# A change to a kernel

A Trainium2 kernel in raw Bass. Each change is traced through the code before it is run; then its result is given, and at the end why.

## The inputs

From the reference program:

~~~python
kernel_name = 'mk_seq_postln_d1_jaxref_r8_7b13cb'
~~~

The reference program's inputs, by name, type and shape:

~~~text
L0_attn_hidden_states: float32 [4, 512, 512]
L0_attn_Wq: float32 [512, 512]
L0_attn_Wk: float32 [128, 512]
L0_attn_Wv: float32 [128, 512]
L0_attn_Wo: float32 [512, 512]
L0_ffn_w1: float32 [1792, 512]
L0_ffn_mean_w1: float32 [1792, 512]
L0_ffn_w2: float32 [512, 1792]
L0_ffn_mean_w2: float32 [512, 1792]
L0_ffn_w3: float32 [1792, 512]
L0_ffn_mean_w3: float32 [1792, 512]
~~~

## The kernel

This version passes the check below. Parts that the changes do not touch are left out, as marked.

~~~python
from contextlib import ExitStack
import numpy as np
import concourse.bass as bass
from concourse import mybir
F32 = mybir.dt.float32
F32R = mybir.dt.float32r
BF16 = mybir.dt.bfloat16
ALU = mybir.AluOpType
ACT = mybir.ActivationFunctionType
AX_X = mybir.AxisListType.X
P = 128
B, S, D = 4, 512, 512
NH, NKV, HD = 32, 8, 16
GH = NH // NKV
F = 1792
KT = D // P
QT = S // P
NT = F // P
SCALE = float(HD) ** -0.5
EPS = 1e-5
MASKED = -3.0e38
ROWS = 6 * HD
Q_PARTS = (0, 0, 1, 1, 0, 2)
K_PARTS = (0, 1, 0, 1, 2, 0)
U1 = [(0, 0, 4), (1, 0, 2), (1, 2, 2)] + [(t, h, 1) for t in (2, 3) for h in range(GH)]
U2 = [(t, h, 1) for t in (0, 1) for h in range(GH)] + [(2, 0, 2), (2, 2, 2), (3, 0, 4)]
NU = len(U1)
LAST2 = [max(n for n, u in enumerate(U2) if u[0] == t) for t in range(QT)]
LAG = 2
NCO = NT
V_TILE, K_TILE = 5, 4
PROJECT = {0: (V_TILE, "cur"), 1: (2, "cur"), 2: (3, "cur"), 4: (0, "nxt"), 5: (K_TILE, "nxt"), 6: (1, "nxt")}
PROJECT_AT = (3, 5, 7, 8)
TURN = {1: 0, 3: 1}
ROPES = {1: 3, 2: 4, 4: 5, 5: 6, 6: 7}
SPLIT_X = {(2, 10): (0, 1), (3, 9): (2,), (3, 10): (3,)}
FIRST = ((K_TILE, 0), (0, 1), (1, 2))
N_ROPE = 5
OUT_STEP = 4
# ... lines 40 to 54 left out
    def __init__(self, b, prev, cur, nxt):
        self.b, self.prev, self.cur, self.nxt = b, prev, cur, nxt
        self.uses = uses(prev, cur, nxt)
        first, full = len(uses(False, True, True)), len(uses(True, True, True))
        if prev and cur and nxt:
            self.g0, self.parity = b * full + (len(FIRST) + first - full), (len(FIRST) + first) % 2
        else:
            self.g0 = len(FIRST) + (first + 2 * full if prev else 0) + (0 if cur else len(uses(True, True, False)))
            self.parity = self.g0 % 2
        assert full % 2 == 0
    def has(self, who):
        return {"prev": self.prev, "cur": self.cur, "nxt": self.nxt}[who]
    def use(self, what, st):
        n = self.uses.get((what, st))
        return None if n is None else (self.g0 + n, (self.parity + n) % 2)
    def behind(self, st, lag):
        g = st - lag
        if g >= 0:
            return (self.b * NKV + g, g) if self.cur else None
        return (self.b * NKV + g, g + NKV) if self.prev else None
    def tile(self, st, lag):
        g = self.behind(st, lag)
        if g is None or g[1] % 2 == 0:
            return None
        d = st - lag
        j = (d - 1) // 2
        return (self.b * KT + j, j % KT, self.b + j // KT)
def split_tile(sec, st):
    k = {0: 0, 1: 1, 3: 2, 4: 3}.get(st)
    return None if k is None or not sec.prev else ((sec.b - 1) * KT + k, k)
class Run:
    def __init__(self, eng, section):
        self.eng, self.section = eng, section
BANKS_P1, BANK_P2, BANK_O, BANK_G = (0, 1, 5), 2, 4, 6
def hold(eng, semaphore, value, passed):
    eng.wait_ge(semaphore, value)
    if not isinstance(value, int):
        eng.sem_inc(passed, 1)
def layer(nc, xt, x, wqkv, wo, wall, cos, sin, ident, identf, mask, out):
    with ExitStack() as top:
        def sem(name):
            return top.enter_context(nc.semaphore(name))
# ... lines 97 to 115 left out
        p1_free = sem("p1_free")
        max_split = sem("max_split")
        max_part = sem("max_part")
        max_in = sem("max_in")
        p2_done = sem("p2_done")
# ... lines 121 to 143 left out
        t_high = sem("t_high")
        t_out = sem("t_out")
# ... lines 146 to 148 left out
        w_out = sem("w_out")
        gu_done = sem("gu_done")
        sig_out = sem("sig_out")
        h_out = sem("h_out")
        y_done = sem("y_done")
        y_free = sem("y_free")
        fchain = sem("fchain")
        var2_out = sem("var2_out")
        std2_out = sem("std2_out")
        shift2_out = sem("shift2_out")
        normed = sem("normed")
        normed_late = sem("normed_late")
        stored = sem("stored")
        passed = sem("passed")
        PS = top.enter_context(nc.psum_tensor("PS", [P, 8, 512], F32))
        y = top.enter_context(nc.sbuf_tensor("y", [P, B * QT, D], F32))
        idf = top.enter_context(nc.sbuf_tensor("idf", [P, P], F32))
        asum = top.enter_context(nc.sbuf_tensor("asum", [P, 3, NCO], F32))
        csum = top.enter_context(nc.sbuf_tensor("csum", [P, 4], F32))
        coef = top.enter_context(nc.sbuf_tensor("coef", [P, 4], F32))
        onesf = top.enter_context(nc.sbuf_tensor("onesf", [P, P], F32))
        bnst = top.enter_context(nc.sbuf_tensor("bnst", [P, QT, 6], F32))
        mv = top.enter_context(nc.sbuf_tensor("mv", [P, QT, 2], F32))
        sd = top.enter_context(nc.sbuf_tensor("sd", [P, QT], F32))
        mean = top.enter_context(nc.sbuf_tensor("mean", [P, QT], F32))
        shift = top.enter_context(nc.sbuf_tensor("shift", [P, QT], F32))
        rs = top.enter_context(nc.sbuf_tensor("rs", [P, QT], F32))
        BANK_Y = 4
        PAIRS = NT // 2
        UNITS = 2 * B
        def turn_bank(n):
            return n % 2 + (2 if n >= (B - 1) * KT else 0)
        o_dram = nc.dram_tensor("o_dram", (KT, 2 * GH, 2 * HD, S), F32, kind="Internal").ap()
        inv_dram = nc.dram_tensor("inv_dram", (KT, 2 * GH, S), F32, kind="Internal").ap()
        k_dram = nc.dram_tensor("k_dram", (3, HD, NKV, S), BF16, kind="Internal").ap()
        with ExitStack() as ctx:
            def sb(name, shape, dt):
                return ctx.enter_context(nc.sbuf_tensor(name, shape, dt))
            NC = NH * HD + 2 * NKV * HD
            NM = 3 * GH * QT
            woH, woL = sb("woH", [P, KT, D], F32R), sb("woL", [P, KT, D], F32R)
            idb, mk = sb("idb", [P, P], BF16), sb("mk", [P, P], BF16)
            Oe = sb("Oe", [P, S], F32)
            Oc = sb("Oc", [P, KT, S], F32)
            den, inv = sb("den", [P, 2 * GH * S // P], F32), sb("inv", [P, 2 * GH * S // P], F32)
            Inv = sb("Inv", [P, S], F32)
            OH, OL = sb("OH", [P, KT, S], F32R), sb("OL", [P, KT, S], F32R)
            negM = sb("negM", [P, 2, GH, QT], F32)
            negR = sb("negR", [P, GH, QT], F32)
            mp_all = sb("mp", [P, P], BF16)
            mp = mp_all[:, 0:NM].rearrange("p (a h t) -> p a h t", a=3, h=GH)
            mT = sb("mT", [NM, P], BF16)
            with ExitStack() as first:
                def sb1(name, shape, dt):
                    return first.enter_context(nc.sbuf_tensor(name, shape, dt))
                wqH, wqL = sb1("wqH", [P, KT, NC], F32R), sb1("wqL", [P, KT, NC], F32R)
                xH, xL = sb1("xH", [P, KT, S], F32R), sb1("xL", [P, KT, S], F32R)
                xraw = sb1("xraw", [P, 2, S], F32)
                cs, sn = sb1("cs", [P, S], F32), sb1("sn", [P, S], F32)
                vT = sb1("vT", [P, S], F32)
                rp = sb1("rp", [P, 2, S], F32)
                co = sb1("co", [P, 2, 2, 512], F32)
                parts = sb1("parts", [P, 3, S], BF16)
                Qs, Ks = sb1("Qs", [P, NH, S], BF16), sb1("Ks", [P, NKV, S], BF16)
                Pt = sb1("Pt", [P, 2, GH, S], F32)
                V = sb1("V", [P, QT, NKV, 2 * HD], F32)
            XH, XL = sb("XH", [P, KT, B, S], F32R), sb("XL", [P, KT, B, S], F32R)
            Wr, WH, WL = [], [], []
            for i in range(2):
                Wr.append(sb(f"Wr{i}", [P, 3, 2, 512], F32))
                WH.append(sb(f"WH{i}", [P, 3, 512], F32R))
                WL.append(sb(f"WL{i}", [P, 3, 512], F32R))
            sg = sb("sg", [P, 2, S], F32)
            hH, hL = sb("hH", [P, 2, S], F32R), sb("hL", [P, 2, S], F32R)
            hb, hf = sb("hb", [P, S], F32), sb("hf", [P, S], F32)
            raw = Qs[:].rearrange("p h s -> p (h s)").bitcast(F32)
            Q0 = NH * S // 2 - KT * (NC + D)
            raw_q = raw[:, Q0:Q0 + KT * NC].rearrange("p (k n) -> p k n", k=KT)
            raw_o = raw[:, Q0 + KT * NC:].rearrange("p (k n) -> p k n", k=KT)
            def g_bank(parity):
                return PS[:, BANK_G + parity, :]
            def sections(run):
                run.section(Section(0, False, True, True))
                for b in range(1, B - 1):
                    run.section(Section(b, True, True, True))
                run.section(Section(B - 1, True, True, False))
                run.section(Section(B, True, False, False))
            with nc.Block() as block:
                @block.sync
                def _(sp):
                    for k in range(KT):
                        if k < 2:
                            sp.dma_start(xraw[:, k], xt[0, :, k, :]).then_inc(xt_in[k], 16)
                        sp.dma_start(raw_q[:, k], wqkv[:, k]).then_inc(wq_in[k], 16)
                    for k in range(2, KT):
                        sp.wait_ge(xsplit, k - 1)
                        sp.dma_start(xraw[:, k % 2, :], xt[0, :, k, :]).then_inc(xt_in[k % 2], 16)
                    for dst, src in ((cs[:], cos), (sn[:], sin), (idb[:], ident), (mk[:], mask), (idf[:], identf),
                                     (raw_o, wo)):
                        sp.dma_start(dst, src).then_inc(raw_in, 16)
                    def load(i, par):
                        for t in range(3):
                            sp.dma_start(Wr[par][:, t], wall[t, i]).then_inc(w_in[par], 16)
                    def load_xt(b, k):
                        hold(sp, xsplit, b * KT + k - 1, passed)
                        sp.dma_start(xraw[:, k % 2, :], xt[b, :, k, :]).then_inc(xt_in[k % 2], 16)
                    def load_co(b, c):
                        hold(sp, co_abs, b * NCO + c + 1, passed)
                        sp.dma_start(co[:, c % 2], wall[b, c]).then_inc(co_in[c % 2], 16)
                    def stack_q(i, r, part, done):
                        hold(sp, done, r + 1, passed)
                        for n in range(6):
                            if Q_PARTS[n] == part:
                                sp.dma_start(Qs[HD * n:HD * (n + 1), 8 * i:8 * i + 8, :],
                                             parts[:, part, :]).then_inc(q_in[i], 16)
                    def keep_k(r, part, done):
                        hold(sp, done, r + 1, passed)
                        sp.dma_start(k_dram[part], parts[:, part, :]).then_inc(k_kept, 16)
                    def stack_k(b, half):
                        hold(sp, k_kept, b * 48, passed)
                        h = slice(4 * half, 4 * half + 4)
                        for n in range(6):
                            sp.dma_start(Ks[HD * n:HD * (n + 1), h, :], k_dram[K_PARTS[n], :, h, :]).then_inc(k_in[half], 16)
                    def stacks(tile, b, r, part):
                        done = (hi_out, mid_out, lo_out)[part]
                        if tile == K_TILE and isinstance(r, int) and r == 0:
                            sp.wait_ge(done, 1)
                            for n in range(6):
                                if K_PARTS[n] == part:
                                    sp.dma_start(Ks[HD * n:HD * (n + 1), :, :], parts[:, part, :]).then_inc(k_in[0], 16)
                        elif tile == K_TILE:
                            keep_k(r, part, done)
# ... lines 281 to 284 left out
                    def section(sec):
                        b = sec.b
                        for st in range(NKV):
                            if not sec.cur and st == 0:
                                sp.wait_ge(p2_done, (B * NKV - 2) * NU)
                                load(0, 0)
                            if sec.nxt and st < NCO // 2:
# ... lines 292 to 315 left out
                            if m:
                                hold(sp, g_free, m[0] + 3, passed)
                                h = GH * sec.behind(st, 1)[1]
                                sp.dma_start(Qs[ROWS:ROWS + 3, h:h + GH, :], mT[:]).then_inc(max_in, 16)
                            t = sec.tile(st, 4)
                            if t:
# ... lines 322 to 330 left out
                            t = sec.tile(st, 3)
# ... lines 332 to 342 left out
                            t = sec.tile(st, 4)
                            if t:
                                hold(sp, o_norm, t[0] + 1, passed)
                                hold(sp, inv_kept, t[0] * 16 + 16, passed)
                                sp.dma_start(Inv[:], inv_dram[t[1]].unsqueeze(1).broadcast_to([2 * GH, HD, S])
                                             ).then_inc(inv_in, 16)
                            if not sec.cur and st == 4:
# ... lines 350 to 361 left out
                    for n in range(2):
                        for done, count, t in ((normed, (B - 1) * QT, n), (normed_late, 0, n + 2)):
                            sp.wait_ge(done, count + n + 1)
                            sp.dma_start(out[B - 1, :, t, :], y[:, (B - 1) * QT + t, :]).then_inc(stored, 16)
                    sp.wait_ge(stored, (B - 1 + QT) * 16)
                @block.gpsimd
                def _(pool):
                    def weight_diff(it, par):
                        pool.wait_ge(w_in[par], (it + 1) * 48)
                        for t in range(3):
                            w = Wr[par][:, t]
                            pool.tensor_tensor(w[:, 0], w[:, 0], w[:, 1], ALU.subtract).then_inc(w_diff, 1)
                    def split_max(g):
                        m = negM[:, g[1] % 2]
                        hold(pool, max_in, g[0] * 16 + 16, passed)
                        hold(pool, p1_free, g[0] * NU + NU + 3, passed)
                        pool.tensor_copy(mp[:, 0], m).then_inc(max_part, 1)
                        pool.wait_ge(max_part, g[0] * 3 + 1)
                        pool.tensor_tensor(negR[:], m, mp[:, 0], ALU.subtract).then_inc(max_part, 1)
                        hold(pool, max_part, g[0] * 3 + 2, passed)
                        pool.tensor_copy(mp[:, 1], negR[:]).then_inc(max_part, 1)
                        pool.wait_ge(max_part, g[0] * 3 + 3)
                        pool.tensor_tensor(mp[:, 2], negR[:], mp[:, 1], ALU.subtract).then_inc(max_split, 1)
                    def rope_add(r, n):
                        pool.wait_ge(g_free, n + 3)
                        pool.tensor_tensor(rp[:, 0], rp[:, 0], rp[:, 1], ALU.add).then_inc(added, 1)
                    def remainder(r):
                        pool.wait_ge(hi_out, r + 1)
                        pool.tensor_tensor(rp[:, 1], rp[:, 0], parts[:, 0], ALU.subtract).then_inc(rest, 1)
                    def low(r):
                        pool.wait_ge(mid_out, r + 1)
                        pool.tensor_tensor(parts[:, 2], rp[:, 1], parts[:, 1], ALU.subtract).then_inc(lo_out, 1)
                    def split_x(b, k):
                        pool.wait_ge(xhigh, b * KT + k + 1)
                        pool.tensor_tensor(xL[:, k], xraw[:, k % 2], xH[:, k].bitcast(F32), ALU.subtract
                                           ).then_inc(xsplit, 1)
                    def diff(b, c):
                        pool.wait_ge(co_in[c % 2], (b * (NCO // 2) + c // 2 + 1) * 16)
                        pool.tensor_tensor(co[:, c % 2, 0], co[:, c % 2, 0], co[:, c % 2, 1],
                                           ALU.subtract).then_inc(co_diff, 1)
                    def section(sec):
                        b = sec.b
                        for st in range(NKV):
# ... lines 405 to 415 left out
                            t = sec.tile(st, 5)
# ... lines 417 to 426 left out
                            if t:
                                pool.wait_ge(o_high, t[0] + 1)
                                pool.tensor_tensor(OL[:, t[1]], Oc[:, t[1]], OH[:, t[1]].bitcast(F32), ALU.subtract
                                                   ).then_inc(o_split, 1)
                            if sec.nxt and st in (2, 3):
# ... lines 432 to 435 left out
                        if sec.prev:
                            pool.wait_ge(std_out, b)
                            pool.tensor_tensor(shift[:], mean[:], rs[:], ALU.mult).then_inc(shift_out, 1)
                    for k in range(KT):
                        split_x(0, k)
# ... lines 441 to 444 left out
                    for b in range(B):
                        pool.wait_ge(std2_out, b + 1)
                        pool.tensor_tensor(shift[:], mean[:], rs[:], ALU.mult).then_inc(shift2_out, 1)
                @block.scalar
                def _(act):
                    def sign(n3, par, t):
                        act.wait_ge(w_diff, n3 + t + 1)
                        act.activation(Wr[par][:, t, 0], Wr[par][:, t, 0], ACT.Sign).then_inc(w_sign, 1)
                    def sigmoid(n, par):
                        act.wait_ge(gu_done, n * 2 + 1)
                        act.wait_ge(h_out, n + 1)
                        act.activation(sg[:, par], PS[:, 2 * par, :], ACT.Sigmoid).then_inc(sig_out, 1)
                    def std(b):
                        act.wait_ge(var2_out, b + 1)
                        act.activation(rs[:], sd[:], ACT.Sqrt).then_inc(std2_out, 1)
                        act.wait_ge(shift2_out, b + 1)
                        for t in range(QT if b < B - 1 else 2):
                            yt = y[:, b * QT + t, :]
                            act.activation(yt, yt, ACT.Identity, bias=shift[:, t:t + 1], scale=rs[:, t:t + 1]
                                           ).then_inc(normed, 1)
                    def pair(it, first, last):
                        for u in range(UNITS):
                            i, b = u // B, u % B
# ... lines 468 to 477 left out
                    def turned_high(n):
                        act.wait_ge(t_done, n + 1)
                        act.activation(XH[:, n % KT, n // KT, :], PS[:, turn_bank(n), :], ACT.Copy).then_inc(t_high, 1)
                    def begin_ffn():
                        sigmoid(0, 0)
                        sigmoid(1, 1)
                    def high(r):
                        act.wait_ge(added, r + 1)
                        act.activation(parts[:, 0], rp[:, 0], ACT.Copy).then_inc(hi_out, 1)
                    def middle(r):
                        act.wait_ge(rest, r + 1)
                        act.activation(parts[:, 1], rp[:, 1], ACT.Copy).then_inc(mid_out, 1)
                    def exp_unit(g, n):
                        t, h, m = U2[n]
                        w = S - P * t
                        act.wait_ge(p2_done, g[0] * NU + n + 1)
                        if h == 0:
                            act.wait_ge(pv_done, g[0] * QT + t + 1)
                        act.activation(Pt[:, t % 2, h:h + m, P * t:S],
                                       PS[:, BANK_P2 + (g[1] * NU + n) % 2, 0:m * w].rearrange("p (m w) -> p m w", m=m),
                                       ACT.Exp, scale=SCALE).then_inc(exped, 1)
                    def o_copy(g):
                        act.wait_ge(pv_done, g[0] * QT + QT + 2)
                        act.wait_ge(o_kept, g[0] * 16 + 16)
                        act.activation(Oe[:], PS[:, BANK_O, :], ACT.Copy).then_inc(o_out, 1)
                    def abs_sum(b, c):
                        act.wait_ge(co_diff, b * NCO + c + 1)
                        act.activation(co[:, c % 2, 1], co[:, c % 2, 0], ACT.Abs,
                                       accum_out=asum[:, b, c:c + 1]).then_inc(co_abs, 1)
                    def section(sec):
                        b = sec.b
                        for st in range(NKV):
# ... lines 510 to 513 left out
                            for n in range(NU):
# ... lines 515 to 530 left out
                                if n == 7 and st == 7 and sec.prev:
                                    act.wait_ge(var_out, b)
                                    act.activation(rs[:], sd[:], ACT.Sqrt).then_inc(std_out, 1)
                                if not sec.cur and st < 2 and n in (2, 4, 6, 8):
                                    turned_high(4 * st + n // 2 - 1)
# ... lines 536 to 569 left out
                def _(dve):
                    flinks = [0, 0]
                    def flink(ins):
                        ins.then_inc(fchain, 1)
                        flinks[1] += 1
                        return flinks[0] + flinks[1]
                    def weights(n3, par, t):
                        dve.wait_ge(w_sign, n3 + t + 1)
                        w = Wr[par][:, t]
                        a = flink(dve.scalar_tensor_tensor(out=w[:, 0], in0=w[:, 0], scalar=coef[:, t:t + 1],
                                                          in1=w[:, 1], op0=ALU.mult, op1=ALU.add))
                        dve.wait_ge(fchain, a)
                        a = flink(dve.tensor_copy(WH[par][:, t], w[:, 0]))
                        dve.wait_ge(fchain, a)
                        dve.tensor_tensor(WL[par][:, t], w[:, 0], WH[par][:, t].bitcast(F32),
                                          ALU.subtract).then_inc(w_out, 1)
                    def silu(n, par):
                        dve.wait_ge(sig_out, n + 1)
                        a = flink(dve.tensor_tensor(hb[:], PS[:, 2 * par, :], sg[:, par], ALU.mult))
                        dve.wait_ge(fchain, a)
                        dve.wait_ge(gu_done, n * 2 + 2)
                        a = flink(dve.tensor_tensor(hf[:], PS[:, 2 * par + 1, :], hb[:], ALU.mult))
                        dve.wait_ge(fchain, a)
                        a = flink(dve.tensor_copy(hH[:, par], hf[:]))
                        dve.wait_ge(fchain, a)
                        dve.tensor_tensor(hL[:, par], hf[:], hH[:, par].bitcast(F32), ALU.subtract).then_inc(h_out, 1)
                    def accumulate(n, b):
                        for t in range(QT):
                            yt = y[:, b * QT + t, :]
                            dve.wait_ge(y_done, n * QT + t + 1)
                            dve.wait_ge(y_free, n * QT + t + 1)
                            dve.tensor_tensor(yt, PS[:, BANK_Y + t, :], yt, ALU.add).then_inc(y_free, 1)
                    def norm(n, b):
                        for t in range(QT):
# ... lines 604 to 613 left out
                        dve.wait_ge(fchain, a)
                        dve.reciprocal(sd[:], sd[:]).then_inc(var2_out, 1)
                        if b == B - 1:
                            dve.wait_ge(std2_out, b + 1)
                            for t in (2, 3):
                                yt = y[:, b * QT + t, :]
                                dve.tensor_scalar(yt, yt, mv[:, t, 0:1], rs[:, t:t + 1], ALU.subtract,
                                                  ALU.mult).then_inc(normed_late, 1)
                    def pair(it, first, last):
                        if not first:
                            flinks[:] = [(it - 1) * FCH_PAIR + FCH_START, 0]
                        for u in range(UNITS):
# ... lines 626 to 631 left out
                            if first and u == 0:
                                weights(3, 1, 2)
                            elif b < 3 and not (last and i == 1) and not (first and i == 0):
                                weights(it * 6 + 3 * i + 3, (i + 1) % 2, b)
                            accumulate(n, b)
                            if last and i == 1:
                                norm(n, b)
                        assert first or last or flinks[1] == FCH_PAIR
                        assert not first or flinks[1] == FCH_START
                    FCH_PAIR = 3 * UNITS + 2 * 6
                    FCH_START = 1 + 2 * 3 + 3 + FCH_PAIR
                    def turned_low(n):
                        dve.wait_ge(t_high, n + 1)
                        dve.tensor_tensor(XL[:, n % KT, n // KT, :], PS[:, turn_bank(n), :],
                                          XH[:, n % KT, n // KT, :].bitcast(F32), ALU.subtract).then_inc(t_out, 1)
                    def coefficients():
                        dve.wait_ge(co_abs, 3 * NCO + 2)
                        flink(dve.tensor_reduce(csum[:, 0:3], asum[:], AX_X, ALU.add))
                    def means():
                        dve.wait_ge(coef_ps, 1)
                        dve.tensor_scalar(coef[:, 0:3], PS[:, 0, 0:3], 1.0 / (F * D), None, ALU.mult).then_inc(coef_out, 1)
                        dve.wait_ge(coef_out, 1)
                    def begin_ffn():
                        weights(0, 0, 2)
                        silu(0, 0)
                        silu(1, 1)
                    links = [0, 0]
                    def link(ins):
                        ins.then_inc(chain, 1)
                        links[1] += 1
                        return links[0] + links[1]
                    def high_x(b, k):
                        dve.wait_ge(xt_in[k % 2], (b * 2 + k // 2 + 1) * 16)
                        dve.tensor_copy(xH[:, k, :], xraw[:, k % 2, :]).then_inc(xhigh, 1)
                    def rope_products(r, use, i):
                        ps, half = g_bank(use[1]), P // 2
                        if i == 0:
                            dve.wait_ge(g_done, use[0] + 1)
                            if not isinstance(r, int) or r:
                                dve.wait_ge(lo_out, r)
                            dve.tensor_tensor(rp[:, 0], ps, cs[:], ALU.mult)
                        elif i == 1:
                            dve.tensor_tensor(rp[0:half, 1], ps[half:P, :], sn[0:half, :], ALU.mult)
                        else:
                            dve.tensor_tensor(rp[half:P, 1], ps[0:half, :], sn[half:P, :], ALU.mult).then_inc(g_free, 1)
                    def maxima(g, n):
                        t, h, m = U1[n]
                        w = P * (t + 1)
                        dve.wait_ge(p1_done, g[0] * NU + n + 1)
                        dve.tensor_reduce(negM[:, g[1] % 2, h:h + m, t],
                                          PS[:, BANKS_P1[(g[1] * NU + n) % 3], 0:m * w].rearrange("p (m w) -> p m w", m=m),
                                          AX_X, ALU.max, negate=True).then_inc(p1_free, 1)
                    def max_copy(g, use):
                        dve.wait_ge(g_done, use[0] + 1)
                        dve.wait_ge(max_in, g[0] * 16 + 16)
                        dve.tensor_copy(mT[:], g_bank(use[1]).bitcast(BF16)[0:NM, 0:P]).then_inc(g_free, 1)
                    def turn_copy(half, use):
                        dve.wait_ge(g_done, use[0] + 1)
                        dve.tensor_copy(V[:, :, 4 * half:4 * half + 4, 0:HD],
                                        g_bank(use[1])[:, 0:2 * P].rearrange("p (t h d) -> p t h d", t=QT, d=HD)
                                        ).then_inc(g_free, 1)
                    def add_out(b, t, use):
                        yt = y[:, b * QT + t, :]
                        if t == 0:
                            dve.wait_ge(xn_in, B * 16)
                        dve.wait_ge(g_done, use[0] + 1)
                        dve.tensor_tensor(yt, g_bank(use[1]), yt, ALU.add).then_inc(g_free, 1)
                    def statistics(b, t, use):
                        yt = y[:, b * QT + t, :]
                        hold(dve, g_free, use[0] + 3, passed)
                        a = link(dve.bn_stats(bnst[:, t], yt))
                        hold(dve, chain, a, passed)
                        a = link(dve.bn_aggr(mv[:, t], bnst[:, t]))
                        if t == QT - 1:
                            dve.wait_ge(chain, a)
                            dve.tensor_scalar(mean[:], mv[:, :, 0], -1.0, None, ALU.mult)
                            a = link(dve.tensor_scalar(sd[:], mv[:, :, 1], EPS, None, ALU.add))
                            dve.wait_ge(chain, a)
                            dve.reciprocal(sd[:], sd[:]).then_inc(var_out, 1)
                    def first_tile(r, n):
                        for i in range(3):
                            rope_products(r, (n, n % 2), i)
                        dve.wait_ge(g_free, n + 3)
                        dve.tensor_tensor(rp[:, 0], rp[:, 0], rp[:, 1], ALU.add).then_inc(added, 1)
                        dve.wait_ge(hi_out, r + 1)
                        dve.tensor_tensor(rp[:, 1], rp[:, 0], parts[:, 0], ALU.subtract).then_inc(rest, 1)
                        dve.wait_ge(mid_out, r + 1)
                        dve.tensor_tensor(parts[:, 2], rp[:, 1], parts[:, 1], ALU.subtract).then_inc(lo_out, 1)
                    CH_SECTION = 2 * QT + 1
                    CH_FIRST = 2 * KT
                    def section(sec):
# ... lines 723 to 728 left out
                        for st in range(NKV):
                            g = (b * NKV + st, st) if sec.cur else None
                            t = sec.tile(st, 4)
                            for n in range(NU):
# ... lines 733 to 741 left out
                                if n in at and sec.use("out", at[n][0]):
                                    of = at[n][0]
                                    (add_out, statistics)[at[n][1]](b - 1, of - OUT_STEP, sec.use("out", of))
                                    if not sec.cur and n == 2 and of < OUT_STEP + 2:
                                        weights(3, 1, of - OUT_STEP)
                                if n == (4 if st == 7 else 3) and sec.use("max", st):
                                    max_copy(sec.behind(st, 1), sec.use("max", st))
                                if n == 4 and t:
                                    dve.wait_ge(den_in, t[0] * 16 + 16)
# ... lines 751 to 754 left out
                                if not sec.prev and st == 1 and n in (2, 4, 6, 8):
                                    k = n // 2 - 1
                                    a = link(dve.tensor_copy(woH[:, k], raw_o[:, k]))
                                    dve.wait_ge(chain, a)
                                    dve.tensor_tensor(woL[:, k], raw_o[:, k], woH[:, k].bitcast(F32), ALU.subtract
                                                      ).then_inc(wsplit, 1)
                                if sec.nxt and (st, n) in SPLIT_X:
# ... lines 762 to 773 left out
                            if not sec.cur and st == 2:
                                for n in range(2 * KT, 3 * KT):
                                    if n % 2 == 0:
                                        weights(0, 0, n // 2 - KT)
                                    turned_low(n)
                            if not sec.cur and st == 3:
                                begin_ffn()
                            if st == NKV - 1 and sec.prev:
                                dve.wait_ge(std_out, b)
                                for t in (2, 3):
                                    yt = y[:, (b - 1) * QT + t, :]
                                    dve.tensor_scalar(yt, yt, mv[:, t, 0:1], rs[:, t:t + 1], ALU.subtract,
                                                      ALU.mult).then_inc(x1_out, 1)
                        assert not full or links[1] == CH_SECTION
                    dve.memset(V[:], 1.0).then_inc(ready0, 1)
                    dve.memset(Ks[:], 1.0).then_inc(ready0, 1)
                    dve.memset(mp_all[:], 0.0).then_inc(ready0, 1)
                    dve.memset(onesf[:], 1.0).then_inc(ready0, 1)
                    for ring in (g_free, exped, pv_done, co_abs, h_out):
                        dve.sem_inc(ring, 2)
                    for ring, free in ((p1_free, 3), (o_out, 1), (o_norm, 1), (o_kept, 16), (max_in, 16), (o_split, 4),
                                       (y_free, 16)):
                        dve.sem_inc(ring, free)
                    for k in range(KT):
                        high_x(0, k)
                        dve.wait_ge(wq_in[k], 16)
                        a = link(dve.tensor_copy(wqH[:, k], raw_q[:, k]))
                        dve.wait_ge(chain, a)
                        dve.tensor_tensor(wqL[:, k], raw_q[:, k], wqH[:, k].bitcast(F32), ALU.subtract).then_inc(wsplit, 1)
                    dve.wait_ge(raw_in, 6 * 16)
                    dve.wait_ge(wsplit, KT)
                    for n, (_, r) in enumerate(FIRST):
                        first_tile(r, n)
                    sections(Run(dve, section))
                    pair(0, True, False)
                    with dve.Fori(1, PAIRS - 1) as it:
                        pair(it, False, False)
                    pair(PAIRS - 1, False, True)
                @block.tensor
                def _(pe):
                    def three(dst, stH, stL, moH, moL, k, n):
                        pe.matmul(dst, stH, moH, start=(k == 0), stop=False)
                        pe.matmul(dst, stH, moL, start=False, stop=False)
                        return pe.matmul(dst, stL, moH, start=False, stop=(k == n - 1))
                    def gate_up(n, n3, par, wpar, b):
                        pe.wait_ge(h_out, n + 1)
                        for t in range(2):
                            pe.wait_ge(w_out, n3 + t + 1)
                            for k in range(KT):
                                c = slice(P * k, P * (k + 1))
                                m = three(PS[:, 2 * par + t, :], WH[wpar][:, t, c], WL[wpar][:, t, c],
                                          XH[:, k, b, :], XL[:, k, b, :], k, KT)
                            m.then_inc(gu_done, 1)
                    def down(n, n3, par, wpar):
                        pe.wait_ge(h_out, n + 3)
                        pe.wait_ge(w_out, n3 + 3)
                        for t in range(QT):
                            pe.wait_ge(y_free, n * QT + t + 13)
                            c = slice(P * t, P * (t + 1))
                            three(PS[:, BANK_Y + t, :], hH[:, par, c], hL[:, par, c], WH[wpar][:, 2], WL[wpar][:, 2],
                                  0, 1).then_inc(y_done, 1)
                    def pair(it, first, last):
                        for u in range(UNITS):
                            i, n, v = u // B, it * UNITS + u, u + 1
                            if first and u == 0:
                                pass
                            elif v < UNITS:
                                if first and v == B - 1:
                                    turn_last()
                                gate_up(n + 1, it * 6 + 3 * (v // B), v % 2, v // B, v % B)
                            elif not last:
                                gate_up(n + 1, it * 6 + 6, 0, 0, 0)
                            down(n, it * 6 + 3 * i, u % 2, i)
                    def turn_x1(n):
                        k, b = n % KT, n // KT
                        for t in range(QT):
                            m = pe.transpose(PS[:, turn_bank(n), P * t:P * (t + 1)], y[:, b * QT + t, P * k:P * (k + 1)],
                                             idf[:])
                        m.then_inc(t_done, 1)
                    def turn_early(n):
                        if n >= 2:
                            pe.wait_ge(t_out, n - 1)
                        turn_x1(n)
                    def turn_last():
                        pe.wait_ge(h_out, 4)
                        pe.wait_ge(x1_out, B * QT)
                        for n in range((B - 1) * KT, B * KT):
                            pe.wait_ge(t_out, n - 1)
                            turn_x1(n)
                        pe.wait_ge(t_out, B * KT)
                    def begin_ffn():
                        pe.wait_ge(t_out, (B - 1) * KT)
                        gate_up(0, 0, 0, 0, 0)
                        pe.wait_ge(exped, B * NKV * NU + 2)
                        gate_up(1, 0, 1, 0, 1)
                    def project(b, tile, use, k):
                        if k == 0:
                            pe.wait_ge(g_free, use[0] + 1)
                        pe.wait_ge(xsplit, b * KT + k + 1)
                        c = slice(P * tile, P * (tile + 1))
                        m = three(g_bank(use[1]), wqH[:, k, c], wqL[:, k, c], xH[:, k], xL[:, k], k, KT)
                        if k == KT - 1:
                            m.then_inc(g_done, 1)
                    def turn(half, use, v_use):
                        hold(pe, g_free, use[0] + 1, passed)
                        hold(pe, g_free, v_use + 3, passed)
                        rows = slice(64 * half, 64 * half + 64)
                        for t in range(QT):
                            m = pe.transpose(g_bank(use[1])[:, 64 * t:64 * (t + 1)], vT[rows, P * t:P * (t + 1)],
                                             idf[rows, rows])
                        m.then_inc(g_done, 1)
                    def pass1(g, n):
                        t, h0, m = U1[n]
                        w = P * (t + 1)
                        bank = PS[:, BANKS_P1[(g[1] * NU + n) % 3], :]
                        pe.wait_ge(p1_free, g[0] * NU + n + (3 if g[1] + n == 0 else 1))
                        for i in range(m):
                            pe.matmul(bank[:, i * w:(i + 1) * w], Qs[0:ROWS, GH * g[1] + h0 + i, P * t:P * (t + 1)],
                                      Ks[0:ROWS, g[1], 0:w], start=True, stop=False)
                            last = pe.matmul(bank[:, (i + 1) * w - P:(i + 1) * w], idb[:], mk[:], start=False, stop=True)
                        last.then_inc(p1_done, 1)
                    def max_transpose(g, use):
                        pe.wait_ge(max_split, g[0] + 1)
                        pe.wait_ge(g_free, use[0] + 1)
                        pe.transpose(g_bank(use[1]).bitcast(BF16)[:, 0:P], mp_all[:], idb[:]).then_inc(g_done, 1)
                    def pass2(g, n):
                        t, h0, m = U2[n]
                        w = S - P * t
                        bank = PS[:, BANK_P2 + (g[1] * NU + n) % 2, :]
                        pe.wait_ge(exped, g[0] * NU + n + 1)
                        if n == 0:
                            pe.wait_ge(max_in, g[0] * 16 + 32)
                        for i in range(m):
                            pe.matmul(bank[:, i * w:(i + 1) * w], Ks[0:ROWS + 3, g[1], P * t:P * (t + 1)],
                                      Qs[0:ROWS + 3, GH * g[1] + h0 + i, P * t:S], start=True, stop=False)
                            last = pe.matmul(bank[:, i * w:i * w + P], mk[:], idb[:], start=False, stop=True)
                        last.then_inc(p2_done, 1)
                    def pv(g, t):
                        if t == 0:
                            pe.wait_ge(o_out, g[0] + 1)
                        pe.wait_ge(exped, g[0] * NU + LAST2[t] + 3)
                        for h in range(GH):
                            last = pe.matmul(PS[32 * h:32 * (h + 1), BANK_O, P * t:S], V[:, t, g[1], :],
                                             Pt[:, t % 2, h, P * t:S], start=(t == 0), stop=(t == QT - 1),
                                             tile_position=(0, 32 * h))
                        last.then_inc(pv_done, 1)
                    def project_out(b, t, use, k):
                        if k == 0:
                            pe.wait_ge(g_free, use[0] + 1)
                            if t == 0:
                                pe.wait_ge(wsplit, 2 * KT)
                        pe.wait_ge(o_split, b * KT + k + 5)
                        c = slice(P * t, P * (t + 1))
                        m = three(g_bank(use[1]), OH[:, k, c], OL[:, k, c], woH[:, k], woL[:, k], k, KT)
                        if k == KT - 1:
                            m.then_inc(g_done, 1)
                    def section(sec):
                        b = sec.b
                        for st in range(NKV):
# ... lines 933 to 941 left out
                            up, out_use = sec.use("project", st), sec.use("out", st)
                            for n in range(NU):
                                if g1:
                                    pass1(g1, n)
# ... lines 946 to 954 left out
                                if not sec.cur and st < 2 and n in (2, 4, 6, 8):
                                    m = 4 * st + n // 2 - 1
                                    if m == 0:
                                        pe.wait_ge(p1_free, B * NKV * NU + 3)
                                        pe.wait_ge(x1_out, (B - 1) * QT)
                                    turn_early(m)
# ... lines 961 to 973 left out
                            if not sec.cur and st == 1:
                                pe.wait_ge(fchain, 1)
                                pe.wait_ge(t_out, 2 * KT)
                                pe.matmul(PS[:, 0, 0:3], onesf[:], csum[:, 0:3], start=True, stop=True).then_inc(coef_ps, 1)
                            if not sec.cur and st == 2:
                                pe.wait_ge(coef_out, 1)
# ... lines 980 to 1007 left out
    def up(w):
        return w.reshape(NT, P, KT, P).transpose(0, 3, 2, 1).reshape(NT, P, D)
    def down(w):
        return w.T.reshape(NT, P, D)
# ... lines 1012 to 1014 left out
def constants():
    inv = (1.0 / 10000.0 ** (np.arange(0, HD, 2, dtype=np.float32) / HD)).astype(np.float32)
    ang = np.outer(np.arange(S, dtype=np.float32), inv).astype(np.float32)
    rows = np.repeat(ang.T, 8, axis=0)
    cos = np.concatenate([np.cos(rows), np.cos(rows)], axis=0)
    sin = np.concatenate([-np.sin(rows), np.sin(rows)], axis=0)
    return {"cos": cos.astype(np.float32), "sin": sin.astype(np.float32),
            "ident": np.eye(P, dtype=np.float32).astype(mybir.dt.np(BF16)), "identf": np.eye(P, dtype=np.float32),
            "mask": np.where(np.tri(P, dtype=bool), np.float32(0), np.float32(MASKED)).astype(mybir.dt.np(BF16))}
_ORDER = ("xt", "x", "wqkv", "wo", "wall", "cos", "sin", "ident", "identf", "mask")
def kernel(**inputs):
    from concourse import bacc
    from concourse.bass_utils import run_bass_kernel_spmd
    arrays = {**lay_out({k: np.asarray(v) for k, v in inputs.items()}), **constants()}
    arrays = {k: np.ascontiguousarray(arrays[k]) for k in _ORDER}
    nc = bacc.Bacc("TRN2", target_bir_lowering=False, num_devices=1)
    args = [nc.dram_tensor(k, a.shape, mybir.dt.from_np(a.dtype), kind="ExternalInput").ap() for k, a in arrays.items()]
    out = nc.dram_tensor("out", (B, P, QT, D), F32, kind="ExternalOutput").ap()
    layer(nc, *args, out)
    r = run_bass_kernel_spmd(nc, [arrays], core_ids=[0])
    return r.results[0]["out"].transpose(0, 2, 1, 3).reshape(B, S, D)
~~~

## The check

Each version is built for the chip and then run in the instruction-level simulator with its race detector on. The run must end, and the outputs must be finite and agree with the reference within bounds. A version can fail by a data race, a semaphore race, a deadlock, NaN or inf, wrong values, a read of memory that it has not written, or a refusal by the build. The simulator fills memory that was never written with NaN and refuses most reads of bytes that still belong to an earlier tile. The race detector takes semaphore waits and drains, with what follows from them, as order. Queue order serves between TensorE's matmuls and transposes, except in the row-tile case below; on another engine it does not order a compute instruction's write after an earlier compute instruction's read, whatever the distance. It also counts as data races, when nothing orders them, two engines on one PSUM bank and 32-partition quadrant, reads included; two matmuls from different row tiles of one tiling mode into one bank and quadrant; and two Pool instructions in which different Q7 cores both read or both write the same 16 partitions, the cores being counted from each operand's start partition. A wait on an engine's compute instruction covers its earlier compute instructions. Most reads of SBUF or PSUM bytes last written under another tensor's name are refused, padding included.

## Change 1, to the kernel above

~~~diff
--- before.py
+++ after.py
@@ -187,14 +187,13 @@
             NC = NH * HD + 2 * NKV * HD
             NM = 3 * GH * QT
             woH, woL = sb("woH", [P, KT, D], F32R), sb("woL", [P, KT, D], F32R)
-            idb, mk = sb("idb", [P, P], BF16), sb("mk", [P, P], BF16)
+            idb = sb("idb", [P, P], BF16)
             Oe = sb("Oe", [P, S], F32)
             Oc = sb("Oc", [P, KT, S], F32)
             den, inv = sb("den", [P, 2 * GH * S // P], F32), sb("inv", [P, 2 * GH * S // P], F32)
             Inv = sb("Inv", [P, S], F32)
             OH, OL = sb("OH", [P, KT, S], F32R), sb("OL", [P, KT, S], F32R)
             negM = sb("negM", [P, 2, GH, QT], F32)
-            negR = sb("negR", [P, GH, QT], F32)
             mp_all = sb("mp", [P, P], BF16)
             mp = mp_all[:, 0:NM].rearrange("p (a h t) -> p a h t", a=3, h=GH)
             mT = sb("mT", [NM, P], BF16)
@@ -206,6 +205,9 @@
                 xraw = sb1("xraw", [P, 2, S], F32)
                 cs, sn = sb1("cs", [P, S], F32), sb1("sn", [P, S], F32)
                 vT = sb1("vT", [P, S], F32)
+                mkw = sb1("mkw", [P, S], BF16)
+                mk = mkw[:, S - P:S]
+                masked = sb1("masked", [P, 3, S], BF16)
                 rp = sb1("rp", [P, 2, S], F32)
                 co = sb1("co", [P, 2, 2, 512], F32)
                 parts = sb1("parts", [P, 3, S], BF16)
@@ -243,7 +245,7 @@
                     for k in range(2, KT):
                         sp.wait_ge(xsplit, k - 1)
                         sp.dma_start(xraw[:, k % 2, :], xt[0, :, k, :]).then_inc(xt_in[k % 2], 16)
-                    for dst, src in ((cs[:], cos), (sn[:], sin), (idb[:], ident), (mk[:], mask), (idf[:], identf),
+                    for dst, src in ((cs[:], cos), (sn[:], sin), (idb[:], ident), (mk, mask), (idf[:], identf),
                                      (raw_o, wo)):
                         sp.dma_start(dst, src).then_inc(raw_in, 16)
                     def load(i, par):
@@ -377,11 +379,11 @@
                         hold(pool, p1_free, g[0] * NU + NU + 3, passed)
                         pool.tensor_copy(mp[:, 0], m).then_inc(max_part, 1)
                         pool.wait_ge(max_part, g[0] * 3 + 1)
-                        pool.tensor_tensor(negR[:], m, mp[:, 0], ALU.subtract).then_inc(max_part, 1)
+                        pool.tensor_tensor(m, m, mp[:, 0], ALU.subtract).then_inc(max_part, 1)
                         hold(pool, max_part, g[0] * 3 + 2, passed)
-                        pool.tensor_copy(mp[:, 1], negR[:]).then_inc(max_part, 1)
+                        pool.tensor_copy(mp[:, 1], m).then_inc(max_part, 1)
                         pool.wait_ge(max_part, g[0] * 3 + 3)
-                        pool.tensor_tensor(mp[:, 2], negR[:], mp[:, 1], ALU.subtract).then_inc(max_split, 1)
+                        pool.tensor_tensor(mp[:, 2], m, mp[:, 1], ALU.subtract).then_inc(max_split, 1)
                     def rope_add(r, n):
                         pool.wait_ge(g_free, n + 3)
                         pool.tensor_tensor(rp[:, 0], rp[:, 0], rp[:, 1], ALU.add).then_inc(added, 1)
@@ -678,9 +680,12 @@
                         t, h, m = U1[n]
                         w = P * (t + 1)
                         dve.wait_ge(p1_done, g[0] * NU + n + 1)
-                        dve.tensor_reduce(negM[:, g[1] % 2, h:h + m, t],
-                                          PS[:, BANKS_P1[(g[1] * NU + n) % 3], 0:m * w].rearrange("p (m w) -> p m w", m=m),
-                                          AX_X, ALU.max, negate=True).then_inc(p1_free, 1)
+                        for i in range(m):
+                            bank = PS[:, BANKS_P1[(g[1] * NU + n) % 3], i * w:(i + 1) * w]
+                            least = dve.tensor_tensor_reduce(masked[:, (g[1] * NU + n) % 3, i * w:(i + 1) * w], bank,
+                                                             mkw[:, S - w:S], -1.0, -MASKED,
+                                                             ALU.add, ALU.min, negM[:, g[1] % 2, h + i, t:t + 1])
+                        least.then_inc(p1_free, 1)
                     def max_copy(g, use):
                         dve.wait_ge(g_done, use[0] + 1)
                         dve.wait_ge(max_in, g[0] * 16 + 16)
@@ -789,6 +794,7 @@
                     dve.memset(Ks[:], 1.0).then_inc(ready0, 1)
                     dve.memset(mp_all[:], 0.0).then_inc(ready0, 1)
                     dve.memset(onesf[:], 1.0).then_inc(ready0, 1)
+                    dve.memset(mkw[:, 0:S - P], 0.0)
                     for ring in (g_free, exped, pv_done, co_abs, h_out):
                         dve.sem_inc(ring, 2)
                     for ring, free in ((p1_free, 3), (o_out, 1), (o_norm, 1), (o_kept, 16), (max_in, 16), (o_split, 4),
@@ -888,9 +894,8 @@
                         bank = PS[:, BANKS_P1[(g[1] * NU + n) % 3], :]
                         pe.wait_ge(p1_free, g[0] * NU + n + (3 if g[1] + n == 0 else 1))
                         for i in range(m):
-                            pe.matmul(bank[:, i * w:(i + 1) * w], Qs[0:ROWS, GH * g[1] + h0 + i, P * t:P * (t + 1)],
-                                      Ks[0:ROWS, g[1], 0:w], start=True, stop=False)
-                            last = pe.matmul(bank[:, (i + 1) * w - P:(i + 1) * w], idb[:], mk[:], start=False, stop=True)
+                            last = pe.matmul(bank[:, i * w:(i + 1) * w], Qs[0:ROWS, GH * g[1] + h0 + i, P * t:P * (t + 1)],
+                                             Ks[0:ROWS, g[1], 0:w], start=True, stop=True)
                         last.then_inc(p1_done, 1)
                     def max_transpose(g, use):
                         pe.wait_ge(max_split, g[0] + 1)
@@ -906,7 +911,7 @@
                         for i in range(m):
                             pe.matmul(bank[:, i * w:(i + 1) * w], Ks[0:ROWS + 3, g[1], P * t:P * (t + 1)],
                                       Qs[0:ROWS + 3, GH * g[1] + h0 + i, P * t:S], start=True, stop=False)
-                            last = pe.matmul(bank[:, i * w:i * w + P], mk[:], idb[:], start=False, stop=True)
+                            last = pe.matmul(bank[:, i * w:i * w + P], mk, idb[:], start=False, stop=True)
                         last.then_inc(p2_done, 1)
                     def pv(g, t):
                         if t == 0:
~~~

### Trace

1. Hunks in diff order.
 - `mk` leaves the long-lived group and only `idb` stays. `negR` is removed.
 - `mkw` ([P,512] BF16) and `masked` ([P,3,512] BF16) join the `first` group after `vT`. `mk` becomes columns 384..511 of `mkw`.
 - The mask DMA now targets `mk` in `mkw`.
 - `split_max` works in place on `m`, a slice of `negM`.
 - `maxima` becomes m `tensor_tensor_reduce` calls, with one `p1_free` increment on the last.
 - DVE zeroes `mkw[:, 0:S - P]`.
 - `pass1` drops its mask matmul. `pass2` still reads `mk` as its stationary operand.

2. Does `maxima` compute the same number? For t=3, w=512, so in1 is `mkw[:, 0:512]`: 384 zeros, then the triangle. For t=0, w=128, so in1 is `mkw[:, 384:512]`. The old matmul added `idb.T @ mk` to the same last P columns. By argument order the call forms (score + mask) times -1 and folds it with min from 3.0e38, which is the negated maximum. The diagonal is never masked, so a real score wins. There is one PSUM input and one SBUF input, and the output is BF16 in SBUF, all legal for VectorE.

3. Are the `masked` slots rewritten in order? NU=11. Unit N's PE wait is `p1_free` >= N+1 with 3 preloaded, so N-2 units are complete and unit N-3 is finished. DVE then waits `p1_done` >= N+1. A batch ends at local unit 87 (slot 0), and the next starts at slot 0, where the value 3 in the wait demands every earlier unit. Inside a unit with m=4, the columns 0..127, 128..255 and so on are disjoint. `least.then_inc` covers the earlier calls. This closes on `(3 if g[1] + n == 0 else 1)`.

4. Is the in-place `split_max` ordered? The copy to `mp[:, 0]` increments `max_part`, and the subtract waits for 3g+1. The next copy waits for 3g+2 and the last subtract for 3g+3. DVE rewrites this parity of `negM` at group g+2. Before that, `max_copy` of group g waited on `g_done` from `max_transpose`, which waited `max_split` >= g+1. The later last read of `m` is therefore covered too.

5. Initial writes of `mkw`. The memset has no increment, but DVE later waits on `chain` for its own later instruction, which covers it. The mask DMA is covered by `dve.wait_ge(raw_in, 6 * 16)`, and PE's first `pass1` depends on DVE progress after that. The memset and the DMA touch disjoint columns.

6. Space, per partition. Top group: 32768 + 512 + 168 + 16 + 16 + 512 + 96 + 32 + 64 = 34184. Long-lived group: 16384 + 256 + 2048 + 8192 + 256 + 2048 + 16384 + 128 + 256 + 256 = 46208. The `first` group ends at 132096, against 131072 for the FFN tensors laid over it. The sum is 212488. Rounding small tensors to 32 bytes adds 120, giving 212608. The Trainium skill's SBUF page gives 224 KiB less 16 KiB of descriptor scratch, which is about 208 KiB. It fits narrowly.

7. The `first` stack closes before `XH` is allocated, so those bytes are reused. Offsets from its base: wqH/wqL 0..24576, xH/xL ..40960, xraw ..45056, cs/sn ..49152, vT ..51200, mkw 51200..52224, masked ..55296, rp ..59392, co ..67584, parts ..70656, Qs ..103424, Ks ..111616, Pt ..128000, V ..132096. On top of them: XH 0..32768 and XL 32768..65536. `mkw` lies inside `XL`. The offset into XL is 18432 = 2*8192 + 2048, so it is k=2, b=1, the first KiB. `turned_low(n)` writes `XL[:, n % KT, n // KT, :]`, so n=6 overwrites all of `mk`.

8. Is `mk` dead by then? Turns run in the last section (`not sec.cur`) at st<2 as m = 4*st + n//2 - 1, so turn 6 falls at st=1, unit 6. The dispatch of `pass2` is in lines left out, but `LAG = 2` and SP's `p2_done` wait of `(B * NKV - 2) * NU` at st=0 fit a lag of two steps. At a lag of one, unit 0 would also need `max_in`, whose DMA follows `max_copy` at unit 3 of that same step. So group 30 is in pass2 at st=0, and group 31 at st=1, units 0..10. Units 7..10 read `mk` after turn 6 is issued.

9. Does anything hold `turned_low(6)` until pass2 unit 10 is over? Its wait is `t_high` >= 7. ACT's `turned_high(6)` waits `t_done` >= 7, which covers only the PE instructions up to turn 6. In the other direction, `turn_early(7)` at unit 8 waits `t_out` >= 6, which covers turned_low 0..5 and not 6. The wait `t_out` >= 2*KT comes only after the step's loop, once units 9 and 10 are issued. The printed DVE waits concern `max_copy` at unit 3 of st=0, `den_in` of older tiles or output projections and other work at later steps. The call site for n=4..7 is left out, but the block at st==2 begins at n=8, and PE needs all eight before st=2, so DVE issues it before its own st==2 block, likely without pass2's end as a condition.

10. The previous placement had `mk` outside this region, and no part of Qs, Ks, Pt or V lay under XH or XL (Qs began at 66560). No earlier wait was therefore needed for `mk`. The DVE write to `XL` and the PE reads of `mk` are unordered. If the write lands first, the mask of the last group becomes FFN data, read under another tensor's name.

11. Remaining shifts: Wr0 at 65536..77824 now covers part of `co`, `parts` and Qs heads 0..6, all retired before its `p2_done` wait. hb and hf now cover V, but `silu` follows `gu_done`, and PE issues that behind the last pv.

12. Ranking: the space sum is tight but fits, and the arithmetic, `negM` and `masked` hold. The fault is the lifetime of `mk` under `XL[:, 2, 1, :]`, unordered on any schedule with a pass2 lag of two. A refused stale read is the other face of the same fault, and wrong values would come behind it. The forecast is a data race between VectorE's write of `XL` and TensorE's read of `mk`.

Verdict before the run: it fails with a data race (chance of passing: 9 in 100).

### Result

The version failed with a data race.

~~~text
RaceCondition: Single-core race (core 0)
WRITE(XL) without proper synchronization with prior op READ(mkw) which is PE instruction #2548, but this WRITE is only synchronized with PE instructions through #2538.
Prior Instruction I-8861 :  PE Matmult out=[dt.float32@PS_set+1792:[[4096, 128], [1, 128]]] in=[dt.bfloat16@idb_set:[[128, 128], [1, 128]], dt.bfloat16@mkw_set+384:[[512, 128], [1, 128]]] start_tensor_calc=False stop_tensor_calc=True tile_size=(128, 128) tile_position=(0, 0)  update:S[p2_done]++1
Current Instruction I-4134 : DVE TensorTensor wait:S[t_high]>=7 out=[dt.float32r@XL_set+4608:[[8192, 128], [1, 512]]] in=[dt.float32@PS_set:[[4096, 128], [1, 512]], dt.float32@XH_set+4608:[[8192, 128], [1, 512]]] op=AluOpType.subtract  update:S[t_out]++1
~~~

## Trying a fix

Steps 7 to 9 hold. `mk` starts 384 elements into `mkw`; XL+4608 is k=2, b=1, written by `turned_low(6)` after `t_high` >= 7. That wait covers PE only through #2538, while #2548 still reads `mk`. The repair should move `mkw` off every FFN tensor.

~~~diff
--- before.py
+++ after.py
@@ -206,6 +206,4 @@
                 cs, sn = sb1("cs", [P, S], F32), sb1("sn", [P, S], F32)
                 vT = sb1("vT", [P, S], F32)
-                mkw = sb1("mkw", [P, S], BF16)
-                mk = mkw[:, S - P:S]
                 masked = sb1("masked", [P, 3, S], BF16)
                 rp = sb1("rp", [P, 2, S], F32)
@@ -215,4 +213,6 @@
                 Pt = sb1("Pt", [P, 2, GH, S], F32)
                 V = sb1("V", [P, QT, NKV, 2 * HD], F32)
+                mkw = sb1("mkw", [P, S], BF16)
+                mk = mkw[:, S - P:S]
             XH, XL = sb("XH", [P, KT, B, S], F32R), sb("XL", [P, KT, B, S], F32R)
             Wr, WH, WL = [], [], []
~~~

The `first` group keeps its 132096 bytes, and `mkw` takes 131072..132096, just past `hf`. `masked` starts at 51200 and lies under XL, but PE waits for all of `p1_free` before its first turn. `Qs` starts at 69632, clear of XL. `V` now lies exactly under `hb` and `hf`, which are likely written behind the last pv. The remaining risk is an overlap whose wait stands in a left-out line; the space total does not grow. Chance of passing: 88 in 100.

The patched version passed the check.

The pass bears the cause out: `mkw` now lies past the last FFN tensor, so no write of `XL` reaches it. The patched version was not run on a chip. It cures the fault, adds no wait and gives up nothing of the change. The pass agrees with the forecast's guess about `hb` and `hf`, which rests on left-out lines, but does not show which wait orders those writes behind the last `pv`. The printed lines show no second place to mend.

## Why change 1 failed

The rule comes from the check: a write must be ordered, by semaphore waits or drains and what follows from them, after an earlier read of the same bytes on another engine. In the kernel before the change, `mk` was in the long-lived group, under no FFN tensor, so it needed no such order.

A run on a chip could go wrong too: the Trainium skill's architecture page says that engines synchronise only through semaphores and calls unsynced concurrent access a real hazard. The failing version was not run on a chip, so wrong masks there were not observed.

The trace in hindsight. Steps 7 to 9 decided it, and they hold. The space sum recounts to 212488, and 212608 rounded, against about 208 KiB; the patched version keeps that total. Step 8 inferred the `pass2` lag, and step 9 the call site of `turned_low` for turn 6, from left-out code; the failing run settles that a mask read is issued after turn 6, though not its group. Steps 2 to 4 judged the arithmetic, `masked` and the in-place `negM` sound, and the passing run agrees. Step 11 is loose where it says that `hb` and `hf` cover `V`: by step 7's offsets `hb` begins at 126976, on the last KiB of `Pt`, and `hf` ends at 131072, 1 KiB before the end of `V`. Its claim that PE issues the gate after the last `pv` still rests on unprinted lines; the pass agrees with it but does not prove it.

To carry over. When a tensor moves into a stack whose bytes are reused later, compute which later tensors land on it, then check that each write there is ordered, directly or through a chain of waits, after the moved tensor's last read on another engine.
